# A change to a kernel

A Trainium2 kernel in raw Bass. Each change is traced through the code before it is run; then its result is given, and at the end why.

## The inputs

The reference program's inputs, by name, type and shape:

~~~text
x: float32 [4, 512, 128]
ctx_1024: float32 [4, 77, 128]
mask_1x1xSxS2_bk1: bool [1, 1, 512, 77]
g_xattn: float32 [2]
g_ffn: float32 [2]
L0_xattn_W_b: float32 [1, 128, 128]
L0_ffn_clip_x: float32 [1]
L0_ffn_clip_down: float32 [1]
L0_ffn_w_gate: float32 [352, 128]
L0_ffn_w_up: float32 [352, 128]
L0_ffn_w_down: float32 [128, 352]
L1_xattn_W_q: float32 [128, 128]
L1_xattn_W_k: float32 [128, 128]
L1_xattn_W_v: float32 [128, 128]
L1_xattn_W_o: float32 [128, 128]
L1_ffn_wqkv: float32 [24, 128]
L1_ffn_w1: float32 [8, 704, 128]
L1_ffn_w2: float32 [8, 128, 352]
~~~

## The kernel

This version passes the check below. Parts that the changes do not touch are left out, as marked.

~~~python
from contextlib import ExitStack
import numpy as np
import concourse.bass as bass
from concourse import mybir
F32, BF16, I8, I32, U32, U8 = (mybir.dt.float32, mybir.dt.bfloat16, mybir.dt.int8, mybir.dt.int32,
                               mybir.dt.uint32, mybir.dt.uint8)
ALU = mybir.AluOpType
ACT = mybir.ActivationFunctionType
AX = mybir.AxisListType
P = 128
EPS = 1e-5
QMAX = 127.0
# ... lines 13 to 15 left out
RSQRT_SEED = float(0x5F3759DF)
def flamingo_kernel(nc, x, ctx_rows, ctxT, mask, scal, wbT, w_gate, w_up, w_down,
                    wqT, wkT, wvT, woT, wqkvT, w1T, w2T, out):
    NB, S, D = x.shape
    KS = ctx_rows.shape[1]
    TB = S // P
    NT = NB * TB
    F = w_gate.shape[0]
    FC = [(c * P, min(P, F - c * P)) for c in range((F + P - 1) // P)]
    NF = len(FC)
    E = w1T.shape[0]
    H, DH = 16, 8
    HG = 32 // DH
    GC = HG * KS
    NG = H // HG
    HK = H * KS
    THIRD = (GC + 2) // 3
    HCH = [(g * GC + t * THIRD, min(THIRD, GC - t * THIRD)) for t in range(3) for g in range(NG)]
    HEADS = [(c0 // KS, (c0 + n - 1) // KS) for c0, n in HCH]
    NCH = len(HCH)
    HU = H // 2 * KS
    TOK = NB * S
    TILES_E = TOK // P
    NULL = E * TILES_E
# ... lines 40 to 45 stand in the diff
    KROWS = KM + KS
    HS = S // 2
    TR = NCH // NG
    NOWHERE = 2 * TOK
    tbl = nc.dram_tensor("expert_rows", ((NULL + 1) * P, ROW), F32, kind="Internal").ap()
    planes = nc.dram_tensor("expert_out", (2 * TOK, D), F32, kind="Internal").ap()
    ctx = ExitStack()
    with ctx:
        def sb(name, shape, dt=F32):
            return ctx.enter_context(nc.sbuf_tensor(name, shape, dt))
        def sem(name):
            return ctx.enter_context(nc.semaphore(name))
        duo = ctx.enter_context(nc.psum_tensor("duo", [P, 2, 512], F32))
# ... lines 59 to 67 stand in the diff
        ident = sb("ident", [P, P]); identb = sb("identb", [P, P], BF16)
        before = sb("before", [P, P], BF16); onesb = sb("onesb", [P, P], BF16); onesf = sb("onesf", [P, P])
        headof = sb("headof", [P, H]); tiny = sb("tiny", [P, 1]); headsel = sb("headsel", [P, HG])
        iota8 = sb("iota8", [P, TB, E])
        region = sb("region", [P, TB, E])
        tokid = sb("tokid", [P, 2, NT], I32)
        scl = sb("scl", [P, 6]); th = sb("th", [P, 6]); sg = sb("sg", [P, 2])
        wbT_s = sb("wbT_s", [P, P]); ctxT_s = sb("ctxT_s", [P, NB * KS]); ctxr = sb("ctxr", [KS, NB, D])
        mA = sb("mA", [P, NB * KS])
        nmA = sb("nmA", [P, NB, TB]); pA = sb("pA", [P, 2, TB, KS])
        sumA = sb("sumA", [P, NB, TB]); rA = sb("rA", [P, NB, TB])
        pTA = sb("pTA", [KS, 2, S])
        wgu = sb("wgu", [P, 2 * NF, D]); wam = sb("wam", [P, 2 * NF + 1]); wsc = sb("wsc", [P, 2 * NF + 1])
        winv = sb("winv", [P, 2 * NF + 1]); wq8 = sb("wq8", [P, 2 * NF, D], I8); wqb = sb("wqb", [P, 2 * NF, D], BF16)
        wguT = sb("wguT", [P, 2 * NF, P], BF16)
        wd = sb("wd", [P, F]); wd8 = sb("wd8", [P, F], I8); wdb = sb("wdb", [P, F], BF16)
        wdT = sb("wdT", [P, NF, P], BF16)
        wdrow = sb("wdrow", [P, P]); wdmul = sb("wdmul", [P, P])
        amx = sb("amx", [P, NB]); am1 = sb("am1", [P, 2]); amr = sb("amr", [1, 2])
        qs = sb("qs", [P, 2]); qi = sb("qi", [P, 2]); gus = sb("gus", [P, 2 * NF]); sdn = sb("sdn", [P, 1])
        h2T = sb("h2T", [P, NB, S]); h8 = sb("h8", [P, NB, S], I8); hb = sb("hb", [P, NB, S], BF16)
        sil = sb("sil", [P, 2, S]); amh = sb("amh", [P, NB, NF])
        NH = NB * NF * S
        space = sb("space", [P, max(NH + NH // 2 + NH // 4, 2 * NCH * S)])
        def part(at, words, pattern, dt=F32, **dims):
            v = space[:, at:at + words]
            return (v if dt == F32 else v.bitcast(dt)).rearrange(f"p ({pattern}) -> p {pattern}", **dims)
        hid = part(0, NH, "b c s", b=NB, c=NF)
        hidb = part(NH, NH // 2, "b c s", BF16, b=NB, c=NF)
        hid8 = part(NH + NH // 2, NH // 4, "b c s", I8, b=NB, c=NF)
# ... lines 98 to 111 stand in the diff
        LAP = NF * P - F
        F0 = [0, P, F - P]
        w1r = sb("w1r", [P, RING, 2 * F])
        w2_s = sb("w2_s", [P, E * NF * D])
        pay = sb("pay", [P, 2, 2, TB, ROW])
        mix = sb("mix", [P, TB, 3 * E]); qk = sb("qk", [P, TB, E, E]); qkm = sb("qkm", [P, TB, E])
        qks = sb("qks", [P, TB, E]); qkr = sb("qkr", [P, TB, E]); qkn = sb("qkn", [P, TB, E]); lg = sb("lg", [P, TB, E])
        top = sb("top", [P, TB, 8]); topi = sb("topi", [P, TB, 8], U32); topf = sb("topf", [P, TB, 2])
        oh = sb("oh", [P, 2, TB, E]); ohs = sb("ohs", [P, TB, E], BF16); prior = sb("prior", [P, NT + 1, E])
# ... lines 121 to 128 left out
        rowi = sb("rowi", [1, NTILE], I32); expi = sb("expi", [1, NTILE], I32)
        w2at = sb("w2at", [1, NTILE], I32)
# ... lines 131 to 133 left out
            used[0] += n
            names = "abcd"[:len(shape)]
            return part(used[0] - n, n, " ".join(names), **dict(zip(names, shape)))
        mpay, my, mhT = reuse(RING, ROW), reuse(RING, D), reuse(2, P)
# ... lines 138 to 153 stand in the diff
            sem(n) for n in ("am_ready", "amT_psum", "amr_ready", "amb_psum", "qscale_ready"))
        h8_ready, hb_ready, gu_psum, sil_ready, hid_ready = (
            sem(n) for n in ("h8_ready", "hb_ready", "gu_psum", "sil_ready", "hid_ready"))
        hid8_ready, hidb_ready, dn_psum, dn_ready = sem("hid8_ready"), sem("hidb_ready"), sem("dn_psum"), sem("dn_ready")
        q_psum, q_ready = sem("q_psum"), sem("q_ready")
        sC_psum, max_ready, split_ready, comb_psum, combT_ready, mneg_copied, pick_made = (
            sem(n) for n in ("sC_psum", "max_ready", "split_ready", "comb_psum", "combT_ready", "mneg_copied", "pick_made"))
        sT_psum, pT_ready, pv_psum, e_gate = sem("sT_psum"), sem("pT_ready"), sem("pv_psum"), sem("e_gate")
        ln_ready, rE_ready, oT_ready, wo_psum, xC_ready = (
            sem(n) for n in ("ln_ready", "rE_ready", "oT_ready", "wo_psum", "xC_ready"))
        mix_psum, qkm_ready, qke_ready, gd_ready, ge_ready, ohs_ready, rank_psum, slot_ready = (
            sem(n) for n in ("mix_psum", "qkm_ready", "qke_ready", "gd_ready", "ge_ready", "ohs_ready", "rank_psum", "slot_ready"))
        pay2_ready, mix_read, rank_read = sem("pay2_ready"), sem("mix_read"), sem("rank_read")
        blank_ready, tbl_blank, rows_sent = sem("blank_ready"), sem("tbl_blank"), [sem("rows_sent0"), sem("rows_sent1")]
        cnt_psum, turns_ready = sem("cnt_psum"), sem("turns_ready")
        e_load = [sem(f"e_load{i}") for i in range(RING)]
        e_scat = [sem(f"e_scat{i}") for i in range(RING)]
        e_hT_psum, e_hT, e_w1, e_sil, e_hid, e_w2, e_y = (
            sem(n) for n in ("e_hT_psum", "e_hT", "e_w1", "e_sil", "e_hid", "e_w2", "e_y"))
        lap_zero = sem("lap_zero")
        w1_load = [sem(f"w1_load{i}") for i in range(RING)]
        y_load = [sem("y_load0"), sem("y_load1")]
        out_ready, out_sent = sem("out_ready"), sem("out_sent")
# ... lines 177 to 186 left out
        quad_no = {q: n for n, q in enumerate(quads)}
        pairs = [wide[:, 0:2, :], wide[:, 2:4, :], duo[:]]
        def pair(kind, b, k, i):
            return pairs[(2 * quad_no[kind, b, k] + i) % 3]
        def emptied(place):
            kind, b, k = quads[place // 2]
            if kind == "max":
                return max_ready, 2 * (TB * b + k) + place % 2 + 1
# ... lines 195 to 200 stand in the diff
            return xs[:, b * TB:(b + 1) * TB, :]
# ... lines 202 to 213 stand in the diff
            sp.dma_start(wd[:], w_down).then_inc(ld_wb, 16)
            for t, w in ((wqT_s, wqT), (wkT_s, wkT), (wvT_s, wvT), (woT_s, woT), (wqkv_s, wqkvT)):
                sp.dma_start(t[:], w).then_inc(ld_wc, 16)
            sp.dma_start(msk[:], mask.rearrange("(j p) k -> p j k", p=P)).then_inc(ld_wc, 16)
            sp.wait_ge(va_ready, 1)
            sp.wait_ge(vblk_zero, 1)
            for c, (c0, n) in enumerate(HCH):
                for hd in range(HEADS[c][0], HEADS[c][1] + 1):
                    a, z = max(c0, hd * KS), min(c0 + n, (hd + 1) * KS)
                    l = hd % HG
                    sp.dma_start(vblk[a - c0:z - c0, c, :, l * DH:(l + 1) * DH],
                                 va[a - hd * KS:z - hd * KS, :, hd * DH:(hd + 1) * DH]).then_inc(vblk_ready, 16)
            w2v = w2_s[:].rearrange("p (e c d) -> p e c d", e=E, c=NF)
            for c, (f0, n) in enumerate(FC):
                sp.dma_start(w2v[P - n:P, :, c, :], w2T[:, f0:f0 + n, :].rearrange("e f d -> f e d")).then_inc(ld_exp, 16)
            def numbers(of, i, n, most):
                _, vs = nc.values_load_multi_w_load_instructions(
# ... lines 231 to 233 left out
            def load_w1(e, j):
                sp.dma_start(w1r[:, j, :], w1T[bass.ds(e, 1), :, :].rearrange("e d f -> d (e f)")).then_inc(w1_load[j], 16)
            def load_x(r, j):
                sp.dma_start(mpay[:, j, :], tbl[bass.ds(r, P), :]).then_inc(e_load[j], 16)
            sp.wait_ge(turns_ready, 1)
# ... lines 239 to 241 left out
            for k in range(2):
                sp.wait_ge(rows_sent[k], 16 * NT)
# ... lines 244 to 248 left out
            def next_loads(i, j, k, e, r):
                sp.wait_ge(e_w1, i - RING + 1)
                load_w1(e, j)
                sp.wait_ge(e_scat[j], 16 * k)
# ... lines 253 to 261 left out
            for j in range(RING):
                sp.wait_ge(e_scat[j], 16 * len(range(j, NTILE, RING)))
            for b in range(NB):
                if b >= 2:
                    sp.wait_ge(out_ready, b - 1)
                for k in range(2):
                    sp.dma_start(yb[:, b % 2, :, k, :], pl_v[k, b]).then_inc(y_load[b % 2], 16)
            for b in range(NB):
                sp.wait_ge(out_ready, b + 1)
                sp.dma_start(out_v[b], xb(b)).then_inc(out_sent, 16)
            sp.wait_ge(out_sent, 16 * NB)
        @block.gpsimd
        def _(pool):
            n_chain = [0]
            def link(ins):
                n_chain[0] += 1
                ins.then_inc(pool_chain, 1)
                pool.wait_ge(pool_chain, n_chain[0])
            link(pool.memset(ident[:], 0.0))
            link(pool.affine_select(out=ident[:], in_=ident[:], compare_op=ALU.not_equal, fill=1.0, base=0,
                                    pattern=[[-1, P]], channel_multiplier=1))
            pool.tensor_copy(identb[:], ident[:]).then_inc(ident_made, 1)
            pool.wait_ge(ident_made, 1)
            pool.memset(wgu[FC[-1][1]:, NF - 1::NF, :], 1.0).then_inc(pads_made, 1)
# ... lines 286 to 288 left out
            link(pool.affine_select(out=before[:], in_=onesf[:], compare_op=ALU.is_gt, fill=0.0, base=0,
                                    pattern=[[1, P]], channel_multiplier=-1))
            for t, p_, c_, n_ in ((headof, 1, -DH, H),):
                link(pool.memset(t[:], 1.0))
                link(pool.affine_select(out=t[:], in_=t[:], compare_op=ALU.is_ge, fill=0.0, base=0,
                                        pattern=[[c_, n_]], channel_multiplier=p_))
                link(pool.affine_select(out=t[:], in_=t[:], compare_op=ALU.is_ge, fill=0.0, base=DH - 1,
                                        pattern=[[-c_, n_]], channel_multiplier=-p_))
# ... lines 297 to 302 stand in the diff
                n = ((NULL + 1) // 3 + 2) // 3
# ... lines 304 to 348 stand in the diff
                pool.wait_ge(pay2_ready, b + 1)
                for j in range(TB):
                    for k in range(2):
                        t = b * TB + j
# ... lines 353 to 357 left out
            def scatter(i, j):
                pool.wait_ge(e_y, i + 1)
                pool.indirect_dma_start(planes, bass.IndirectOffsetOnAxis(ap=mpay[:, j, D:D + 1].bitcast(I32), axis=0),
# ... lines 361 to 363 left out
                scatter(i, i % RING)
        @block.scalar
        def _(act):
# ... lines 367 to 397 stand in the diff
                act.activation(hb[:, b, :], h8[:, b, :], ACT.Copy).then_inc(hb_ready, 1)
            for u in range(NB * NF):
                c, n = u % NF, FC[u % NF][1]
# ... lines 401 to 403 left out
                act.activation(sil[0:n, u % 2, :], wide[0:n, 2 * (u % 2), :], ACT.Silu, scale=gus[0:n, c:c + 1]).then_inc(sil_ready, 1)
            for b in range(NB):
                act.wait_ge(hid8_ready, b + 1)
                for c, (_, n) in enumerate(FC):
                    act.activation(hidb[0:n, b, c, :], hid8[0:n, b, c, :], ACT.Copy).then_inc(hidb_ready, 1)
            def copy_q(b):
                act.wait_ge(q_psum, b + 1)
                act.activation(qT[:, b, :], bank[1][:], ACT.Copy).then_inc(q_ready, 1)
# ... lines 412 to 414 left out
            def copy_comb(b):
                act.wait_ge(comb_psum, b + 1)
                act.activation(combT[0:KROWS, b % 2, :], bank[0][:].bitcast(BF16)[0:KROWS, 0:S], ACT.Copy).then_inc(combT_ready, 1)
            def expT(b, t, pair_no):
                if pair_no == 0:
                    act.wait_ge(sT_psum, TR * b + t + 1)
# ... lines 421 to 424 left out
                for i in range(2):
                    c = NG * t + 2 * pair_no + i
                    w = HCH[c][1]
                    act.activation(pT[0:w, (NCH * b + c) % (2 * NCH), :], pair("exp", b, t, pair_no)[0:w, i, :], ACT.Exp,
                                   scale=float(DH) ** -0.5).then_inc(pT_ready, 1)
            def recip(b, half):
# ... lines 431 to 434 left out
                act.activation(lnS[:, n % 2, :], obank(b, half)[:, HS:S], ACT.Ln, bias=tiny[:]).then_inc(ln_ready, 1)
                act.wait_ge(ln_ready, n + 1)
                act.activation(rE[:, n % 2, :], lnS[:, n % 2, :], ACT.Exp, scale=-1.0).then_inc(rE_ready, 1)
# ... lines 438 to 480 left out
            def e_copy_hT(i, p, buf=True):
# ... lines 482 to 484 left out
                act.activation(mhT[:, p, :], bank[3 * p][:, 0:P], ACT.Copy).then_inc(e_hT, 1)
# ... lines 486 to 506 left out
        def _(pe):
            def transpose_h(n, src):
                pe.wait_ge(h_ready, n + 1)
                if n >= 1:
                    pe.wait_ge(hT_ready, n)
                for j in range(TB):
# ... lines 513 to 531 stand in the diff
                for j in range(TB):
# ... lines 533 to 539 stand in the diff
                    ins = pe.matmul(bank[3][:, j * P:(j + 1) * P], pTA[:, b % 2, j * P:(j + 1) * P], ctxr[:, b, :])
                ins.then_inc(oA_psum, 1)
            def weights_B():
                pe.wait_ge(wq_ready, 1)
                for c in range(2 * NF):
                    pe.transpose(wide[:, 1, :].bitcast(BF16)[:, c * P:(c + 1) * P], wqb[:, c, :], identb[:])
# ... lines 546 to 576 stand in the diff
                pe.transpose(bank[1][0:1, 320:320 + P], am1[:, k:k + 1], ident[:]).then_inc(amT_psum, 1)
                pe.wait_ge(amr_ready, k + 1)
                pe.matmul(bank[1][:, 448:449], onesf[0:1, :], amr[0:1, k:k + 1]).then_inc(amb_psum, 1)
            column_max(0)
            for u in range(NB * NF):
                b, c = divmod(u, NF)
                n = FC[c][1]
# ... lines 584 to 589 stand in the diff
                    pe.wait_ge(hid_ready, u - 1)
                pe.matmul(wide[0:n, 2 * (u % 2), :], wguT[:, c, 0:n], hb[:, b, :])
                pe.matmul(wide[0:n, 2 * (u % 2) + 1, :], wguT[:, NF + c, 0:n], hb[:, b, :]).then_inc(gu_psum, 1)
# ... lines 593 to 609 left out
            def query(b):
# ... lines 611 to 613 left out
                pe.matmul(bank[1][:], wqT_s[:], hT[:, b % 2, :]).then_inc(q_psum, 1)
# ... lines 615 to 766 left out
            def places(i, n):
                _, vs = nc.values_load_multi_w_load_instructions(
# ... lines 769 to 790 left out
            pe.wait_ge(ld_exp, 16 * NF)
            pe.wait_ge(lap_zero, 1)
# ... lines 793 to 815 left out
        def _(dve):
            n_chain = [0]
            def link(ins):
# ... lines 819 to 839 stand in the diff
                for k in range(3):
                    link(dve.tensor_tensor(t, y, y, ALU.mult))
# ... lines 842 to 849 stand in the diff
                    ins = dve.tensor_scalar(dst[:, j, :], xs[:, (n % NB) * TB + j, :],
                                            mv[:, n, j, 0:1], rstd[:, n, j:j + 1], ALU.subtract, ALU.mult)
                ins.then_inc(h_ready, 1)
# ... lines 853 to 864 stand in the diff
                link(dve.reciprocal(rA[:, b, :], sumA[:, b, :]))
                if b == 0:
                    dve.wait_ge(gates_ready, 1)
                link(dve.tensor_scalar(rA[:, b, :], rA[:, b, :], th[:, 0:1], None, ALU.mult))
            def A3(b):
                dve.wait_ge(oA_psum, b + 1)
                for j in range(TB):
                    t = b * TB + j
                    ins = dve.scalar_tensor_tensor(out=xs[:, t, :], in0=bank[3][:, j * P:(j + 1) * P], scalar=rA[:, b, j:j + 1],
                                                   in1=xs[:, t, :], op0=ALU.mult, op1=ALU.add)
                ins.then_inc(xA_ready, 1)
                dve.wait_ge(xA_ready, b + 1)
                stats(NB + b)
            def A4(b):
                normalise(NB + b, h[:, b % 2])
                link(dve.tensor_reduce(amx[:, b:b + 1], h[:, b % 2], AX.XY, ALU.max, apply_absolute_value=True))
            def weights_B():
                dve.wait_ge(ld_wb, 80)
                dve.wait_ge(pads_made, 1)
                dve.tensor_reduce(wam[:, 0:2 * NF], wgu[:], AX.X, ALU.max, apply_absolute_value=True)
# ... lines 885 to 937 stand in the diff
                dve.wait_ge(amT_psum, k + 1)
                dve.tensor_reduce(amr[0:1, k:k + 1], bank[1][0:1, 320:320 + P], AX.X, ALU.max).then_inc(amr_ready, 1)
                dve.wait_ge(amb_psum, k + 1)
                link(dve.tensor_scalar(qs[:, k:k + 1], bank[1][:, 448:449], sg[:, k:k + 1], 1.0 / QMAX, ALU.mult, ALU.mult))
                link(dve.reciprocal(qi[:, k:k + 1], qs[:, k:k + 1]))
            link(dve.tensor_scalar(sg[:], th[:, 4:6], 0.5, 0.5, ALU.mult, ALU.add))
# ... lines 944 to 946 left out
            for b in range(NB):
                dve.wait_ge(hT_ready, NB + b + 1)
                dve.tensor_scalar(h8[:, b, :], h2T[:, b, :], qi[:, 0:1], None, ALU.mult).then_inc(h8_ready, 1)
# ... lines 950 to 966 left out
            def max_of(b, j):
                dve.wait_ge(sC_psum, TB * b + j + 1)
                for i in range(2):
                    dve.tensor_reduce(mC[:, b % 2, j, i * 2 * HG:(i + 1) * 2 * HG].rearrange("p (g l) -> p g l", g=2),
                                      pair("max", b, j, i)[:, :, 0:GC].rearrange("p g (l k) -> p g l k", l=HG),
                                      AX.X, ALU.max).then_inc(max_ready, 1)
            for b in range(NB + 1):
                if b < NB:
                    dve.wait_ge(dn_psum, b + 1)
                    dve.tensor_tensor(dn[:, b % 2], bank[2 + b % 2][:].rearrange("p (j d) -> p j d", j=TB),
                                      wdmul[:, None, :].broadcast_to([P, TB, D]), ALU.mult).then_inc(dn_ready, 1)
# ... lines 978 to 1177 left out
~~~

## The check

Each version is built for the chip and then run in the instruction-level simulator with its race detector on. The run must end, and the outputs must be finite and agree with the reference within bounds. A version can fail by a data race, a semaphore race, a deadlock, NaN or inf, wrong values, a read of memory that it has not written, or a refusal by the build. The simulator fills memory that was never written with NaN and refuses most reads of bytes that still belong to an earlier tile.

## Change 1, to the kernel above

~~~diff
--- before.py
+++ after.py
@@ -40,6 +40,7 @@
     NTILE = (2 * TOK + E * (P - 1)) // P
     ROW = D + 4
     RING = 8
+    WARM = 6
     LOOPS = (NTILE - 4) // RING
     NPART = 3
     KM = NPART * H
@@ -59,9 +60,9 @@
         bank = [ctx.enter_context(nc.psum_tensor(f"bank{i}", [P, 512], F32)) for i in range(2)] + [duo[:, 0, :], duo[:, 1, :]]
         wide = ctx.enter_context(nc.psum_tensor("wide", [P, 4, 512], F32))
         xs = sb("xs", [P, NT, D])
-        st = sb("st", [P, 2, TB, 6])
+        st = sb("st", [P, NB, TB, 6])
         mv = sb("mv", [P, 4 * NB, TB, 2])
-        rv = sb("rv", [P, NB, TB]); rt = sb("rt", [P, NB, TB]); rvp = sb("rvp", [P, TB]); rtp = sb("rtp", [P, TB])
+        rv = sb("rv", [P, NB, TB]); rt = sb("rt", [P, NB, TB]); rvp = sb("rvp", [P, NB - 1, TB]); rtp = sb("rtp", [P, NB - 1, TB])
         rstd = sb("rstd", [P, 4 * NB, TB])
         h = sb("h", [P, 2, TB, D])
         hT = sb("hT", [P, 2, S])
@@ -98,14 +99,14 @@
         pT = part(0, 2 * NCH * S, "c s", c=2 * NCH)
         dn = sb("dn", [P, 2, TB, D])
         wqT_s = sb("wqT_s", [P, P]); wkT_s = sb("wkT_s", [P, P]); wvT_s = sb("wvT_s", [P, P]); woT_s = sb("woT_s", [P, P])
-        kT = sb("kT", [P, NB * KS]); kblk = sb("kblk", [P, NB, GC])
+        kblk = sb("kblk", [P, NB, GC])
         va = sb("va", [KS, NB, D]); vblk = sb("vblk", [P, NCH, NB, HG * DH])
         msk = sb("msk", [P, TB, KS], U8); mneg = sb("mneg", [P, TB, KS], BF16)
         qT = h2T
         mC = sb("mC", [P, 2, TB, H]); mR = sb("mR", [P, TB, H])
         comb = sb("comb", [P, 2, TB, KROWS], BF16)
         combT = sb("combT", [P, 2, S], BF16)
-        pick = sb("pick", [P, H, KS], BF16)
+        pick = sb("pick", [P, H, KS], BF16); partof = sb("partof", [P, H])
         hones = sb("hones", [P, TR, HG * DH])
         lnS = sb("lnS", [P, 2, HS]); rE = sb("rE", [P, 2, HS]); rN = sb("rN", [P, 2, HS]); oT = sb("oT", [P, S])
         wqkv_s = sb("wqkv_s", [P, 3 * E])
@@ -138,16 +139,16 @@
         msil, mhidT = reuse(2, NF, P), reuse(2, NF, P)
         yb = reuse(2, TB, 2, D)
         ld_x = [sem(f"ld_x{b}") for b in range(NB)]
-        ld_ctx, ld_scal, ld_wb, ld_wc, ld_exp = sem("ld_ctx"), sem("ld_scal"), sem("ld_wb"), sem("ld_wc"), sem("ld_exp")
+        ld_ctx, ld_ctxr, ld_scal, ld_wb, ld_wc, ld_exp = sem("ld_ctx"), sem("ld_ctxr"), sem("ld_scal"), sem("ld_wb"), sem("ld_wc"), sem("ld_exp")
         ident_made, pads_made, consts_made = sem("ident_made"), sem("pads_made"), sem("consts_made")
         pool_chain, dve_chain, act_chain = sem("pool_chain"), sem("dve_chain"), sem("act_chain")
         stats_ready, rstd_ready, h_ready, hT_psum, hT_ready = (sem("stats_ready"), sem("rstd_ready"), sem("h_ready"),
                                                                sem("hT_psum"), sem("hT_ready"))
         gates_ready = sem("gates_ready")
         mA_psum, mA_ready = sem("mA_psum"), sem("mA_ready")
-        sA_psum, sA_sub, pA_ready, pTA_psum, pTA_ready, oA_psum, xA_ready = (
-            sem(n) for n in ("sA_psum", "sA_sub", "pA_ready", "pTA_psum", "pTA_ready", "oA_psum", "xA_ready"))
-        wq_ready, wT_psum, wT_ready, wdrow_psum = sem("wq_ready"), sem("wT_psum"), sem("wT_ready"), sem("wdrow_psum")
+        sA_psum, nmA_ready, pA_ready, pTA_psum, pTA_ready, oA_psum, xA_ready = (
+            sem(n) for n in ("sA_psum", "nmA_ready", "pA_ready", "pTA_psum", "pTA_ready", "oA_psum", "xA_ready"))
+        wq8_ready, wq_ready, wT_psum, wT_ready, wdrow_psum, hsel_ready = sem("wq8_ready"), sem("wq_ready"), sem("wT_psum"), sem("wT_ready"), sem("wdrow_psum"), sem("hsel_ready")
         kv_psum, kT_ready, va_ready, vblk_zero, vblk_ready, mneg_ready = (
             sem(n) for n in ("kv_psum", "kT_ready", "va_ready", "vblk_zero", "vblk_ready", "mneg_ready"))
         am_ready, amT_psum, amr_ready, amb_psum, qscale_ready = (
@@ -195,6 +196,9 @@
             return pT_ready, NG * (TR * b + k) + 2 * (place % 2 + 1)
         def obank(b, half):
             return bank[2] if b == NB - 1 and half else bank[1][:]
+        def sbank(b):
+            return wide[:, 3, :] if b % 2 else bank[1][:]
+        rsqrt_turns = [1] + [NB + b for b in range(NB - 1)] + list(range(2 * NB, 3 * NB + 2))
         def keys(t):
             return slice(THIRD * t, THIRD * t + HCH[NG * t][1])
         def xb(b):
@@ -202,12 +206,8 @@
         block = ctx.enter_context(nc.Block())
         @block.sync
         def _(sp):
-            sp.dma_start(wbT_s[:], wbT).then_inc(ld_ctx, 16)
-            sp.dma_start(ctxT_s[:], ctxT).then_inc(ld_ctx, 16)
             for b in range(NB):
                 sp.dma_start(xb(b), x_v[b]).then_inc(ld_x[b], 16)
-            sp.dma_start(scl[:], scal[None, :].broadcast_to([P, 6])).then_inc(ld_scal, 16)
-            sp.dma_start(ctxr[:], ctx_rows.rearrange("b k d -> k b d")).then_inc(ld_ctx, 16)
             for w, k in ((w_gate, 0), (w_up, NF)):
                 sp.dma_start(wgu[:, k:k + 2, :], w[0:2 * P, :].rearrange("(c p) d -> p c d", p=P)).then_inc(ld_wb, 16)
                 sp.dma_start(wgu[0:FC[-1][1], k + 2, :], w[2 * P:F, :]).then_inc(ld_wb, 16)
@@ -297,6 +297,38 @@
             link(pool.memset(tiny[:], TINY))
             pool.memset(onesb[:], 1.0).then_inc(consts_made, 1)
             pool.wait_ge(consts_made, 2)
+            pool.iota(iota8[:], [[0, TB], [1, E]], base=0, channel_multiplier=0, allow_small_or_imprecise_dtypes=True)
+            pool.iota(region[:], [[0, TB], [TILES_E * P, E]], base=0, channel_multiplier=0,
+                      allow_small_or_imprecise_dtypes=True)
+            pool.iota(tokid[:], [[TOK, 2], [P, NT]], base=0, channel_multiplier=1)
+            link(pool.memset(hones[:], 1.0))
+            hv = hones[:].rearrange("p t (l d) -> p t l d", l=HG)
+            link(pool.affine_select(out=hv, in_=hv, compare_op=ALU.is_ge, fill=0.0, base=0,
+                                    pattern=[[THIRD, TR], [-KS, HG], [0, DH]], channel_multiplier=1))
+            link(pool.affine_select(out=hv, in_=hv, compare_op=ALU.is_ge, fill=0.0, base=KS - 1,
+                                    pattern=[[-THIRD, TR], [KS, HG], [0, DH]], channel_multiplier=-1))
+            def rsqrt(n):
+                turn_ = rsqrt_turns.index(n) + 1
+                pool.wait_ge(stats_ready, turn_)
+                k = NB - 1 if n == 1 else 1
+                y, v, t = rstd[:, n:n + k, :], rvp[:, 0:k, :], rtp[:, 0:k, :]
+                link(pool.tensor_scalar(v, mv[:, n:n + k, :, 1], EPS, None, ALU.add))
+                link(pool.tensor_scalar(y.bitcast(I32), v.bitcast(I32), -0.5, RSQRT_SEED, ALU.mult, ALU.add))
+                for k in range(3):
+                    link(pool.tensor_tensor(t, y, y, ALU.mult))
+                    link(pool.tensor_tensor(t, t, v, ALU.mult))
+                    link(pool.tensor_scalar(t, t, -0.5, 1.5, ALU.mult, ALU.add))
+                    ins = pool.tensor_tensor(y, y, t, ALU.mult)
+                    if k < 2:
+                        link(ins)
+                ins.then_inc(rstd_ready, 1)
+                pool.wait_ge(rstd_ready, turn_)
+            for n in rsqrt_turns[0:NB]:
+                rsqrt(n)
+            link(pool.tensor_tensor(partof[:], ident[:, 0:H], ident[:, H:2 * H], ALU.add))
+            link(pool.tensor_tensor(partof[:], partof[:], ident[:, 2 * H:KM], ALU.add))
+            pool.tensor_tensor(pick[:], partof[:, :, None].broadcast_to([P, H, KS]),
+                               ident[:, None, KM:KROWS].broadcast_to([P, H, KS]), ALU.add).then_inc(pick_made, 1)
             link(pool.memset(blank[:], 0.0))
             link(pool.memset(blank[:, :, D:D + 1].bitcast(I32), NOWHERE))
             for k in range(3):
@@ -304,45 +336,13 @@
                 a, z = k * n, min((k + 1) * n, (NULL + 1) // 3)
                 pool.dma_start(tbl_v[:, a:z, :], blank[:].rearrange("p r c -> p (r c)")[:, None, :]
                                .broadcast_to([P, z - a, 3 * ROW])).then_inc(tbl_blank, 16)
-            pool.memset(vblk[:], 0.0).then_inc(vblk_zero, 1)
-            pool.memset(w2_s[0:LAP, :].rearrange("p (e c d) -> p e c d", e=E, c=NF)[:, :, NF - 1, :], 0.0).then_inc(lap_zero, 1)
-            pool.iota(iota8[:], [[0, TB], [1, E]], base=0, channel_multiplier=0, allow_small_or_imprecise_dtypes=True)
-            pool.iota(region[:], [[0, TB], [TILES_E * P, E]], base=0, channel_multiplier=0,
-                      allow_small_or_imprecise_dtypes=True)
-            pool.iota(tokid[:], [[TOK, 2], [P, NT]], base=0, channel_multiplier=1)
             pool.iota(turn[:], [[1, NTILE], [0, E]], base=0, channel_multiplier=0, allow_small_or_imprecise_dtypes=True)
             pool.memset(pay[:], 0.0)
             pool.memset(prior[:, 0, :], 0.0).then_inc(consts_made, 1)
-            def rsqrt(n):
-                pool.wait_ge(stats_ready, n - 2 * NB + 1)
-                y = rstd[:, n, :]
-                link(pool.tensor_scalar(rvp[:], mv[:, n, :, 1], EPS, None, ALU.add))
-                link(pool.tensor_scalar(y.bitcast(I32), rvp[:].bitcast(I32), -0.5, RSQRT_SEED, ALU.mult, ALU.add))
-                for k in range(3):
-                    link(pool.tensor_tensor(rtp[:], y, y, ALU.mult))
-                    link(pool.tensor_tensor(rtp[:], rtp[:], rvp[:], ALU.mult))
-                    link(pool.tensor_scalar(rtp[:], rtp[:], -0.5, 1.5, ALU.mult, ALU.add))
-                    ins = pool.tensor_tensor(y, y, rtp[:], ALU.mult)
-                    if k < 2:
-                        link(ins)
-                ins.then_inc(rstd_ready, 1)
-                pool.wait_ge(rstd_ready, n - 2 * NB + 1)
-            link(pool.memset(hones[:], 1.0))
-            hv = hones[:].rearrange("p t (l d) -> p t l d", l=HG)
-            link(pool.affine_select(out=hv, in_=hv, compare_op=ALU.is_ge, fill=0.0, base=0,
-                                    pattern=[[THIRD, TR], [-KS, HG], [0, DH]], channel_multiplier=1))
-            link(pool.affine_select(out=hv, in_=hv, compare_op=ALU.is_ge, fill=0.0, base=KS - 1,
-                                    pattern=[[-THIRD, TR], [KS, HG], [0, DH]], channel_multiplier=-1))
-            link(pool.memset(pick[:], 0.0))
-            for k in range(NPART):
-                link(pool.affine_select(out=pick[:], in_=pick[:], compare_op=ALU.not_equal, fill=1.0, base=k * H,
-                                        pattern=[[1, H], [0, KS]], channel_multiplier=-1))
-            pool.affine_select(out=pick[:], in_=pick[:], compare_op=ALU.not_equal, fill=1.0, base=KM,
-                               pattern=[[0, H], [1, KS]], channel_multiplier=-1).then_inc(pick_made, 1)
             pool.wait_ge(mneg_ready, 1)
             for k in range(2):
                 pool.tensor_copy(comb[:, k, :, KM:KROWS], mneg[:]).then_inc(mneg_copied, 1)
-            for n in range(2 * NB, 3 * NB + 2):
+            for n in rsqrt_turns[NB:]:
                 rsqrt(n)
             def send(b):
                 pool.wait_ge(slot_ready, b + 1)
@@ -367,31 +367,72 @@
             def copy_hT(n, dst):
                 act.wait_ge(hT_psum, n + 1)
                 act.activation(dst, bank[0][:], ACT.Copy).then_inc(hT_ready, 1)
+            act.dma_start(wbT_s[:], wbT).then_inc(ld_ctx, 16)
+            act.dma_start(ctxT_s[:], ctxT).then_inc(ld_ctx, 16)
+            act.dma_start(scl[:], scal[None, :].broadcast_to([P, 6])).then_inc(ld_scal, 16)
+            act.dma_start(ctxr[:], ctx_rows.rearrange("b k d -> k b d")).then_inc(ld_ctxr, 16)
+            act.wait_ge(ident_made, 1)
+            act.activation(vblk[:].rearrange("p c b d -> p c (b d)"), ident[:, None, :].broadcast_to([P, NCH, P]), ACT.Copy,
+                           scale=0.0).then_inc(vblk_zero, 1)
+            act.activation(w2_s[0:LAP, :].rearrange("p (e c d) -> p e c d", e=E, c=NF)[:, :, NF - 1, :],
+                           ident[0:LAP, None, :].broadcast_to([LAP, E, P]), ACT.Copy, scale=0.0).then_inc(lap_zero, 1)
             act.wait_ge(ld_scal, 16)
             act.activation(th[:, 0:4], scl[:, 0:4], ACT.Tanh).then_inc(act_chain, 1)
             act.activation(th[:, 4:6], scl[:, 4:6], ACT.Tanh, scale=0.5).then_inc(gates_ready, 1)
+            act.wait_ge(mA_psum, 1)
+            act.activation(mA[:], wide[:, 0, 0:NB * KS], ACT.Copy).then_inc(mA_ready, 1)
             def A0(b):
                 if b >= 2:
                     act.wait_ge(sA_psum, b - 1)
                 copy_hT(b, hT[:, b % 2, :])
             def A1(b):
-                act.wait_ge(sA_sub, b + 1)
-                act.activation(pA[:, b % 2], pA[:, b % 2], ACT.Exp).then_inc(pA_ready, 1)
+                act.wait_ge(nmA_ready, b + 1)
+                if b >= 2:
+                    act.wait_ge(pTA_psum, b - 1)
+                for j in range(TB):
+                    ins = act.activation(pA[:, b % 2, j, :], sbank(b)[:, j * KS:(j + 1) * KS], ACT.Exp, bias=nmA[:, b, j:j + 1])
+                ins.then_inc(pA_ready, 1)
             def A2(b):
                 act.wait_ge(pTA_psum, b + 1)
                 if b >= 2:
                     act.wait_ge(oA_psum, b - 1)
                 act.activation(pTA[:, b % 2, :], bank[2][0:KS, :], ACT.Copy).then_inc(pTA_ready, 1)
-            for b in range(2):
-                A0(b)
-            for s in range(NB + 1):
-                if s < NB:
-                    A1(s)
-                if s + 2 < NB:
-                    A0(s + 2)
-                if 0 <= s - 1 < NB:
-                    A2(s - 1)
-            for b in range(NB):
+            def weights_B():
+                act.wait_ge(wq8_ready, 1)
+                act.activation(wqb[:], wq8[:], ACT.Copy)
+                act.activation(wdb[:], wd8[:], ACT.Copy).then_inc(wq_ready, 1)
+                act.wait_ge(wT_psum, 1)
+                act.activation(wguT[:].rearrange("p c f -> p (c f)"), wide[:, 1, :].bitcast(BF16)[:, 0:2 * NF * P], ACT.Copy)
+                for c, (_, n) in enumerate(FC):
+                    act.activation(wdT[0:n, c, :], wide[0:n, 2, :].bitcast(BF16)[:, c * P:(c + 1) * P], ACT.Copy)
+                act.wait_ge(wdrow_psum, 1)
+                act.activation(wdrow[:], wide[:, 2, 2 * P:3 * P], ACT.Copy).then_inc(wT_ready, 1)
+            def weights_C():
+                act.wait_ge(kv_psum, 1)
+                act.wait_ge(hsel_ready, 1)
+                for l in range(HG):
+                    ins = act.activation(kblk[:, :, l * KS:(l + 1) * KS], wide[:, 0, 0:NB * KS].rearrange("p (b k) -> p b k", b=NB),
+                                         ACT.Copy, scale=headsel[:, l:l + 1])
+                ins.then_inc(kT_ready, 1)
+                act.wait_ge(kv_psum, 2)
+                act.activation(va[:], wide[0:KS, 3, :].rearrange("p (b d) -> p b d", b=NB), ACT.Copy).then_inc(va_ready, 1)
+            A0(0)
+            A1(0)
+            A0(1)
+            A2(0)
+            A0(2)
+            A0(3)
+            A1(1)
+            A2(1)
+            A1(2)
+            A1(3)
+            weights_B()
+            A2(2)
+            copy_hT(NB, h2T[:, 0, :])
+            A2(3)
+            copy_hT(NB + 1, h2T[:, 1, :])
+            weights_C()
+            for b in range(2, NB):
                 copy_hT(NB + b, h2T[:, b, :])
             for b in range(NB):
                 act.wait_ge(h8_ready, b + 1)
@@ -513,19 +554,29 @@
                     ins = pe.transpose(bank[0][:, j * P:(j + 1) * P], src[:, j, :], ident[:])
                 ins.then_inc(hT_psum, 1)
             pe.wait_ge(ident_made, 1)
-            pe.wait_ge(ld_ctx, 48)
+            def keep_warm(count):
+                for i in range(count):
+                    pe.matmul(wide[:, 0, 320:320 + P], identb[:], identb[:])
+            keep_warm(24)
+            pe.wait_ge(ld_ctx, 32)
             pe.matmul(wide[:, 0, 0:NB * KS], wbT_s[:], ctxT_s[:]).then_inc(mA_psum, 1)
+            keep_warm(24)
+            def A0(n):
+                keep_warm(WARM)
+                transpose_h(n, h[:, n % 2])
             def A1(b):
+                keep_warm(WARM)
                 pe.wait_ge(hT_ready, b + 1)
                 if b == 0:
                     pe.wait_ge(mA_ready, 1)
-                if b >= 1:
-                    pe.wait_ge(sA_sub, b)
-                for j in range(TB):
-                    ins = pe.matmul(bank[1][:, j * KS:(j + 1) * KS], hT[:, b % 2, j * P:(j + 1) * P],
+                if b >= 2:
+                    pe.wait_ge(pA_ready, b - 1)
+                for j in range(TB):
+                    ins = pe.matmul(sbank(b)[:, j * KS:(j + 1) * KS], hT[:, b % 2, j * P:(j + 1) * P],
                                     mA[:, b * KS:(b + 1) * KS])
                 ins.then_inc(sA_psum, 1)
             def A2(b):
+                keep_warm(WARM)
                 pe.wait_ge(pA_ready, b + 1)
                 if b >= 1:
                     pe.wait_ge(pTA_ready, b)
@@ -533,7 +584,10 @@
                     ins = pe.transpose(bank[2][0:KS, j * P:(j + 1) * P], pA[:, b % 2, j, :], ident[:])
                 ins.then_inc(pTA_psum, 1)
             def A3(b):
+                keep_warm(WARM)
                 pe.wait_ge(pTA_ready, b + 1)
+                if b == 0:
+                    pe.wait_ge(ld_ctxr, 16)
                 if b >= 1:
                     pe.wait_ge(xA_ready, b)
                 for j in range(TB):
@@ -546,31 +600,36 @@
                 for c, (f0, n) in enumerate(FC):
                     ins = pe.transpose(wide[0:n, 2, :].bitcast(BF16)[:, c * P:(c + 1) * P], wdb[:, f0:f0 + n], identb[:])
                 ins.then_inc(wT_psum, 1)
-                pe.matmul(wide[:, 3, 0:P], wsc[:, 2 * NF:2 * NF + 1].broadcast_to([P, P]), ident[:]).then_inc(wdrow_psum, 1)
+                pe.matmul(wide[:, 2, 2 * P:3 * P], wsc[:, 2 * NF:2 * NF + 1].broadcast_to([P, P]), ident[:]).then_inc(wdrow_psum, 1)
             def weights_C():
                 pe.wait_ge(ld_wc, 96)
-                pe.wait_ge(wT_ready, 1)
+                pe.wait_ge(pA_ready, NB)
                 pe.matmul(wide[:, 0, 0:NB * KS], wkT_s[:], ctxT_s[:]).then_inc(kv_psum, 1)
                 for b in range(NB):
-                    ins = pe.matmul(wide[0:KS, 1, b * P:(b + 1) * P], ctxT_s[:, b * KS:(b + 1) * KS], wvT_s[:])
+                    ins = pe.matmul(wide[0:KS, 3, b * P:(b + 1) * P], ctxT_s[:, b * KS:(b + 1) * KS], wvT_s[:])
                 ins.then_inc(kv_psum, 1)
-            for b in range(2):
-                transpose_h(b, h[:, b % 2])
-            for s in range(NB + 2):
-                if s < NB:
-                    A1(s)
-                if s + 2 < NB:
-                    transpose_h(s + 2, h[:, s % 2])
-                if 0 <= s - 2 < NB:
-                    A3(s - 2)
-                if 0 <= s - 1 < NB:
-                    A2(s - 1)
-                if s == NB - 1:
-                    weights_B()
-                if s == NB:
-                    weights_C()
-            for b in range(NB):
-                transpose_h(NB + b, h[:, b % 2])
+            A0(0)
+            A1(0)
+            A0(1)
+            A2(0)
+            A1(1)
+            A0(2)
+            A3(0)
+            A0(3)
+            A1(2)
+            A1(3)
+            A2(1)
+            A3(1)
+            weights_B()
+            A2(2)
+            A3(2)
+            A0(NB)
+            A2(3)
+            A3(3)
+            A0(NB + 1)
+            weights_C()
+            A0(NB + 2)
+            A0(NB + 3)
             def column_max(k):
                 pe.wait_ge(am_ready, k + 1)
                 pe.wait_ge(consts_made, 1)
@@ -584,6 +643,7 @@
                 if c == 0:
                     pe.wait_ge(hb_ready, b + 1)
                 if u == 0:
+                    pe.wait_ge(wT_ready, 1)
                     pe.wait_ge(va_ready, 1)
                     pe.wait_ge(kT_ready, 1)
                 if u >= 2:
@@ -819,21 +879,54 @@
                 n_chain[0] += 1
                 ins.then_inc(dve_chain, 1)
                 dve.wait_ge(dve_chain, n_chain[0])
+            def own_rsqrt(n):
+                return n == 0 or n == 2 * NB - 1 or n >= 3 * NB + 2
+            def bn_stat(n, j):
+                return dve.bn_stats(st[:, n % NB, j, :], xs[:, (n % NB) * TB + j, :])
+            def bn_sum(n, j):
+                return dve.bn_aggr(mv[:, n, j, :], st[:, n % NB, j, :])
             def stats(n):
                 for j in range(TB):
-                    ins = dve.bn_stats(st[:, n % 2, j, :], xs[:, (n % NB) * TB + j, :])
+                    ins = bn_stat(n, j)
                 link(ins)
                 for j in range(TB):
-                    ins = dve.bn_aggr(mv[:, n, j, :], st[:, n % 2, j, :])
-                if 2 * NB <= n < 3 * NB + 2:
-                    ins.then_inc(stats_ready, 1)
-                elif n >= 3 * NB:
+                    ins = bn_sum(n, j)
+                if own_rsqrt(n):
                     link(ins)
                     rsqrt(mv[:, n, :, 1], rstd[:, n, :], rv[:, 0], rt[:, 0])
-                elif n % NB == NB - 1:
-                    link(ins)
-                    n -= NB - 1
-                    rsqrt(mv[:, n:n + NB, :, 1], rstd[:, n:n + NB, :], rv[:], rt[:])
+                else:
+                    ins.then_inc(stats_ready, 1)
+            def first_stats():
+                dve.wait_ge(ld_x[0], 16)
+                for j in range(TB):
+                    ins = bn_stat(0, j)
+                link(ins)
+                for j in range(TB):
+                    ins = bn_sum(0, j)
+                link(ins)
+                at = [TB]
+                def link_over(ins):
+                    n_chain[0] += 1
+                    ins.then_inc(dve_chain, 1)
+                    n, j = divmod(at[0], TB)
+                    at[0] += 1
+                    if n < NB:
+                        if j == 0:
+                            dve.wait_ge(ld_x[n], 16)
+                        bn_stat(n, j)
+                    dve.wait_ge(dve_chain, n_chain[0])
+                y, v, t = rstd[:, 0, :], rv[:, 0], rt[:, 0]
+                link_over(dve.tensor_scalar(v, mv[:, 0, :, 1], EPS, None, ALU.add))
+                link_over(dve.tensor_scalar(y.bitcast(I32), v.bitcast(I32), -0.5, RSQRT_SEED, ALU.mult, ALU.add))
+                for k in range(3):
+                    link_over(dve.tensor_tensor(t, y, y, ALU.mult))
+                    link_over(dve.scalar_tensor_tensor(out=t, in0=t, scalar=-0.5, in1=v, op0=ALU.mult, op1=ALU.mult))
+                    link_over(dve.scalar_tensor_tensor(out=y, in0=t, scalar=1.5, in1=y, op0=ALU.add, op1=ALU.mult))
+                link(bn_stat(NB - 1, TB - 1))
+                for n in range(1, NB):
+                    for j in range(TB):
+                        ins = bn_sum(n, j)
+                ins.then_inc(stats_ready, 1)
             def rsqrt(var, y, v, t):
                 link(dve.tensor_scalar(v, var, EPS, None, ALU.add))
                 link(dve.tensor_scalar(y.bitcast(I32), v.bitcast(I32), -0.5, RSQRT_SEED, ALU.mult, ALU.add))
@@ -842,8 +935,8 @@
                     link(dve.scalar_tensor_tensor(out=t, in0=t, scalar=-0.5, in1=v, op0=ALU.mult, op1=ALU.mult))
                     link(dve.scalar_tensor_tensor(out=y, in0=t, scalar=1.5, in1=y, op0=ALU.add, op1=ALU.mult))
             def normalise(n, dst):
-                if 2 * NB <= n < 3 * NB + 2:
-                    dve.wait_ge(rstd_ready, n - 2 * NB + 1)
+                if not own_rsqrt(n):
+                    dve.wait_ge(rstd_ready, rsqrt_turns.index(1 if n < NB else n) + 1)
                 if n >= 2:
                     dve.wait_ge(hT_psum, n - 1)
                 for j in range(TB):
@@ -853,12 +946,8 @@
                 dve.wait_ge(h_ready, n + 1)
             def A1(b):
                 dve.wait_ge(sA_psum, b + 1)
-                s = bank[1][:, 0:TB * KS].rearrange("p (j k) -> p j k", k=KS)
-                link(dve.tensor_reduce(nmA[:, b, :], s, AX.X, ALU.max))
-                if b >= 2:
-                    dve.wait_ge(pTA_psum, b - 1)
-                dve.tensor_tensor(pA[:, b % 2], s, nmA[:, b, :, None].broadcast_to([P, TB, KS]),
-                                  ALU.subtract).then_inc(sA_sub, 1)
+                dve.tensor_reduce(nmA[:, b, :], sbank(b)[:, 0:TB * KS].rearrange("p (j k) -> p j k", k=KS), AX.X, ALU.max,
+                                  negate=True).then_inc(nmA_ready, 1)
             def A2(b):
                 dve.wait_ge(pA_ready, b + 1)
                 link(dve.tensor_reduce(sumA[:, b, :], pA[:, b % 2], AX.X, ALU.add))
@@ -885,53 +974,38 @@
                 link(dve.tensor_reduce(wam[:, 2 * NF:], wd[:], AX.X, ALU.max, apply_absolute_value=True))
                 link(dve.tensor_scalar(wsc[:], wam[:], 1.0 / QMAX, None, ALU.mult))
                 link(dve.reciprocal(winv[:], wsc[:]))
+            def weights_B2():
                 dve.tensor_tensor(wq8[:], wgu[:], winv[:, 0:2 * NF, None].broadcast_to([P, 2 * NF, D]), ALU.mult)
-                link(dve.tensor_scalar(wd8[:], wd[:], winv[:, 2 * NF:], None, ALU.mult))
-                dve.tensor_copy(wqb[:], wq8[:])
-                dve.tensor_copy(wdb[:], wd8[:]).then_inc(wq_ready, 1)
-            def weights_B2():
-                dve.wait_ge(wT_psum, 1)
-                dve.tensor_copy(wguT[:].rearrange("p c f -> p (c f)"), wide[:, 1, :].bitcast(BF16)[:, 0:2 * NF * P])
-                for c, (_, n) in enumerate(FC):
-                    dve.tensor_copy(wdT[0:n, c, :], wide[0:n, 2, :].bitcast(BF16)[:, c * P:(c + 1) * P])
-                dve.wait_ge(wdrow_psum, 1)
-                dve.tensor_copy(wdrow[:], wide[:, 3, 0:P]).then_inc(wT_ready, 1)
+                dve.tensor_scalar(wd8[:], wd[:], winv[:, 2 * NF:], None, ALU.mult).then_inc(wq8_ready, 1)
             def weights_C():
-                dve.wait_ge(kv_psum, 1)
                 dve.wait_ge(consts_made, 2)
-                dve.tensor_reduce(headsel[:], headof[:].rearrange("p (g l) -> p l g", g=NG), AX.X, ALU.add)
-                link(dve.tensor_copy(kT[:], wide[:, 0, 0:NB * KS]))
-                for l in range(HG):
-                    ins = dve.tensor_scalar(kblk[:, :, l * KS:(l + 1) * KS], kT[:].rearrange("p (b k) -> p b k", b=NB),
-                                            headsel[:, l:l + 1], None, ALU.mult)
-                ins.then_inc(kT_ready, 1)
-                dve.wait_ge(kv_psum, 2)
-                dve.tensor_copy(va[:], wide[0:KS, 1, :].rearrange("p (b d) -> p b d", b=NB)).then_inc(va_ready, 1)
+                dve.tensor_reduce(headsel[:], headof[:].rearrange("p (g l) -> p l g", g=NG), AX.X, ALU.add).then_inc(hsel_ready, 1)
+                dve.wait_ge(ld_wc, 96)
                 dve.tensor_scalar(mneg[:], msk[:], -BIG, None, ALU.mult).then_inc(mneg_ready, 1)
-            for b in range(NB):
-                dve.wait_ge(ld_x[b], 16)
-                stats(b)
-            dve.wait_ge(mA_psum, 1)
-            dve.tensor_copy(mA[:], wide[:, 0, 0:NB * KS]).then_inc(mA_ready, 1)
-            for b in range(2):
-                normalise(b, h[:, b % 2])
-            for s in range(NB + 2):
-                if s < NB:
-                    A1(s)
-                if s + 2 < NB:
-                    normalise(s + 2, h[:, s % 2])
-                if 0 <= s - 2 < NB:
-                    A3(s - 2)
-                if 0 <= s - 1 < NB:
-                    A2(s - 1)
-                if s == NB - 2:
-                    weights_B()
-                if s == NB - 1:
-                    weights_B2()
-                if s == NB:
-                    weights_C()
-            for b in range(NB):
-                A4(b)
+            first_stats()
+            normalise(0, h[:, 0])
+            weights_B()
+            A1(0)
+            normalise(1, h[:, 1])
+            normalise(2, h[:, 0])
+            A2(0)
+            normalise(3, h[:, 1])
+            A1(1)
+            A3(0)
+            A1(2)
+            A1(3)
+            weights_B2()
+            A2(1)
+            A3(1)
+            A2(2)
+            A4(0)
+            A3(2)
+            A2(3)
+            A4(1)
+            A3(3)
+            weights_C()
+            A4(2)
+            A4(3)
             def quant_scale(k, src):
                 link(dve.tensor_reduce(am1[:, k:k + 1], src, AX.XY if k else AX.X, ALU.max))
                 dve.sem_inc(am_ready, 1)
~~~

### Trace

1. Hunks, in the diff's order.
- Constants and buffers: `WARM = 6`; `st` gets NB slots; `rvp`, `rtp` get NB-1 rows; `kT` goes; `partof` comes. `pA` is not in the diff and stays `[P, 2, TB, KS]`.
- Semaphores: `sA_sub` becomes `nmA_ready`; `ld_ctxr`, `wq8_ready`, `hsel_ready` are new.
- `sbank(b)`: `wide[:, 3]` for odd b, `bank[1]` for even b. `rsqrt_turns` is new.
- SP loses four loads; Activation issues them.
- Pool: iotas, `hones` and a wider `rsqrt` move earlier; `pick` is built from `ident`; the `vblk` and `w2_s` memsets go.
- Activation: zeroes `vblk` and the `w2_s` lap, copies `mA`, does the biased Exp from PSUM, casts and copies the weights, makes `kblk` and `va`; the order is written out by hand.
- PE: `keep_warm` into `wide[:, 0, 320:448]`; new order; `wdrow` in `wide[:, 2, 256:384]`; `va` product in `wide[:, 3]`.
- DVE: `first_stats`, `own_rsqrt`, negated max, shorter weight steps, new order. The hand-written orders name batches 0 to 3, so NB = 4; `TB * P` = S fills one 512-column bank, so TB = 4.

2. Statistics. `first_stats` starts `at` at 4. `link_over` is called 2 + 3·3 = 11 times, covering indices 4 to 14; `link(bn_stat(NB - 1, TB - 1))` covers 15. All sixteen `st` entries exist before `bn_sum`. `rsqrt_turns` is [1, 4, 5, 6, 8, ..., 13]. Pool turn 1 covers rows 1 to 3 with k = 3, which fits `rvp`. `normalise(1..3)` waits `rstd_ready` 1; `normalise(4)` waits 2. Stats 7 and 14 onward are DVE's own. The later `stats_ready` increments come in the order 4, 5, 6, 8, ..., as the turns do. This closes.

3. New operands. `partof` sums ident columns 0:16, 16:32 and 32:48, giving 1 where p = h + 16k below 48; adding `ident[:, None, KM:KROWS]` gives the key rows, as the old selects did. `vblk` viewed as `p c (b d)` has 4·32 = 128 columns, matching `ident`. The lap rows `0:LAP` do not meet the DMA rows `P-n:P`, since P - n = LAP. Both zero fills read `ident` after `ident_made`. The `kblk` copy takes a `[P, 1]` scale, which the Trainium skill allows for ScalarE; its writer increments `hsel_ready`, which is waited for. Whether a left-out line still names `kT` cannot be seen.

4. Could the hand-written orders deadlock? Activation reaches A2(1) after A1(1) and waits `pTA_psum` 2. PE reaches A2(1) after A1(3), which needs `hT_ready` 4 (Activation A0(3), earlier) and `pA_ready` 2 (A1(1), earlier). DVE's A3(0) needs `oA_psum` 1, and PE's A3(0) precedes A1(2). PE `weights_B` needs `wq_ready`, from Activation after A1(3), whose `wq8_ready` comes from `weights_B2`, after DVE's A1(3). PE A0(4) needs `h_ready` 5 from DVE A4(0), which precedes DVE's A3(2). Pool waits `mneg_ready` only after turns 1, 4, 5 and 6, and `weights_C` on DVE needs no later turn. No cycle appears.

5. Score banks. PE A1(2) rewrites `bank[1]` after `pA_ready` 1, and A1(3) rewrites `wide[:, 3]` after `pA_ready` 2. Activation reads each bank after `nmA_ready`, and its `pA_ready` follows that read. DVE's max read ends before `nmA_ready`. PE's `va` product into `wide[:, 3]` waits `pA_ready` NB. The banks close.

6. The two `pA` slots. Slot b % 2 is written by Activation `act.activation(pA[:, b % 2, j, :], ...)`, read by PE's transpose in A2(b), and read by DVE's `tensor_reduce(sumA[:, b, :], pA[:, b % 2], ...)` in A2(b). Before reuse, Activation A1(b) waits `nmA_ready` b+1 and, for b >= 2, `pTA_psum` b-1. The second wait covers only PE's read. Does the first cover DVE's read?
- b = 2, slot 0: DVE runs A2(0), which is linked, before A1(2). `nmA_ready` 3 therefore implies the slot-0 sum is done. Closed.
- b = 3, slot 1: DVE's order is `A1(2)`, `A1(3)`, `weights_B2()`, `A2(1)`. `nmA_ready` 4 is sent by A1(3), before A2(1) has read slot 1. It does not cover that read.

7. Is there another edge that holds Activation A1(3) behind DVE A2(1)? Activation runs `A1(1) A2(1) A1(2) A1(3)`. A1(3) needs `nmA_ready` 4 and `pTA_psum` 2. PE increments `pTA_psum` to 2 in A2(1), which waits only `pA_ready` 2 and `pTA_ready` 1. A1(2) needs `nmA_ready` 3 and `pTA_psum` 1. None depends on DVE's A2(1). In the other direction, DVE A2(1) waits `pA_ready` 2, which batch 1 satisfies; it does not wait for batch 3. So Activation's write of batch 3 into `pA[:, 1]` and DVE's read of batch 1 from `pA[:, 1]` are unordered both ways.
The old code had an edge: DVE itself wrote `pA` in A1(b), and its order placed A2(b-2) before A1(b). Moving the writer to Activation and A2(1) behind A1(3) removes it.
The window is real. DVE spends `weights_B2` on 2·NF·D = 768 elements per partition, plus F more, before A2(1). Activation can finish A2(1) and A1(2) and begin A1(3) in that time. If it gets there first, `sumA[:, 1]` is batch 3's sum.

8. `keep_warm`. After `mA_psum`, PE issues `keep_warm(24)` into `wide[:, 0, 320:448]` while Activation may read `wide[:, 0, 0:NB * KS]` to make `mA`. No wait separates them, and the PSUM page says that a TensorE write and a ScalarE read in one bank and quadrant collide even at disjoint columns. The same holds after `weights_C`: `A0(NB + 2)` warms bank `wide[:, 0]` while Activation makes `kblk` from it.

9. `wdrow` in `wide[:, 2, 2 * P:3 * P]` is written after `wT_psum`, while Activation may read the `wdT` source in the same bank before it waits `wdrow_psum`. The columns are disjoint (bf16 0:384 is fp32 0:192), but the bank is shared. Whether the simulator flags same-bank accesses at disjoint columns is not shown, so steps 8 and 9 are supporting, not needed.

10. Weighing. The `pA[:, 1]` race of steps 6 and 7 is on the same bytes, with no semaphore path in either direction, on every schedule. The bank sharing of steps 8 and 9 comes under the same heading and may be met earlier. Wrong sums would be a consequence, but the race detector should speak first. The forecast is a data race, most surely between Activation's A1(3) write and DVE's A2(1) read.

Verdict before the run: it fails with a data race (chance of passing: 4 in 100).

### Result

The version failed with a data race.

~~~text
PsumBankConflict: PSUM bank conflict (core 0): Activation READ(wide) and the earlier PE WRITE(wide) both use PSUM bank 4, partitions 0-31, and nothing orders them: the earlier instruction is PE instruction #45 and engine Activation is only synchronized with PE instructions through #25.
Prior Instruction I-1508 :  PE Matmult out=[dt.float32@wide_set+320:[[2048, 128], [1, 128]]] in=[dt.bfloat16@identb_set:[[128, 128], [1, 128]], dt.bfloat16@identb_set:[[128, 128], [1, 128]]] start_tensor_calc=True stop_tensor_calc=True tile_size=(128, 128) tile_position=(0, 0) 
Current Instruction I-1056 : ACT Activation wait:S[mA_psum]>=1 out=[dt.float32@mA_set:[[308, 128], [1, 308]]] in=[dt.float32@wide_set:[[2048, 128], [1, 308]], 0, 1, 0] func=ActivationFunctionType.Copy  update:S[mA_ready]++1
~~~

## Trying a fix

Step 8 found it: PE #45 is a `keep_warm` matmul into `wide_set+320`, bank 4; Activation's `mA` copy waits only `mA_psum` 1, hence #25. Warming needs an idle bank, there and after `weights_C`. Steps 6, 7 and 9 name two further gaps, mended as well.

~~~diff
--- before.py
+++ after.py
@@ -404,7 +404,7 @@
                 act.wait_ge(wT_psum, 1)
                 act.activation(wguT[:].rearrange("p c f -> p (c f)"), wide[:, 1, :].bitcast(BF16)[:, 0:2 * NF * P], ACT.Copy)
+                act.wait_ge(wdrow_psum, 1)
                 for c, (_, n) in enumerate(FC):
                     act.activation(wdT[0:n, c, :], wide[0:n, 2, :].bitcast(BF16)[:, c * P:(c + 1) * P], ACT.Copy)
-                act.wait_ge(wdrow_psum, 1)
                 act.activation(wdrow[:], wide[:, 2, 2 * P:3 * P], ACT.Copy).then_inc(wT_ready, 1)
             def weights_C():
@@ -555,7 +555,8 @@
                 ins.then_inc(hT_psum, 1)
             pe.wait_ge(ident_made, 1)
+            warm = [1]
             def keep_warm(count):
                 for i in range(count):
-                    pe.matmul(wide[:, 0, 320:320 + P], identb[:], identb[:])
+                    pe.matmul(wide[:, warm[0], 320:320 + P], identb[:], identb[:])
             keep_warm(24)
             pe.wait_ge(ld_ctx, 32)
@@ -595,4 +596,5 @@
                 ins.then_inc(oA_psum, 1)
             def weights_B():
+                warm[0] = 0
                 pe.wait_ge(wq_ready, 1)
                 for c in range(2 * NF):
@@ -603,4 +605,5 @@
                 pe.matmul(wide[:, 2, 2 * P:3 * P], wsc[:, 2 * NF:2 * NF + 1].broadcast_to([P, P]), ident[:]).then_inc(wdrow_psum, 1)
             def weights_C():
+                warm[0] = 1
                 pe.wait_ge(ld_wc, 96)
                 pe.wait_ge(pA_ready, NB)
@@ -994,7 +997,7 @@
             A3(0)
             A1(2)
+            A2(1)
             A1(3)
             weights_B2()
-            A2(1)
             A3(1)
             A2(2)
~~~

Warming uses `wide[:, 1]` until `weights_B`, then `wide[:, 0]`, free since `mA_ready`, then `wide[:, 1]` again, whose read precedes `pTA_ready` 3. `wdrow_psum` now precedes every read of its bank. DVE's A2(1) needs only `pA_ready` 2, so moving it adds no cycle, and `nmA_ready` 4 covers its read. No memory is added. The left-out readers of `wdrow` and a further hidden fault are the main risk, but passing looks likelier. Chance of passing: 80 in 100.

The patched version passed the check.

The run confirms that the three mends together pass; none was tested alone, so the `pA` and `wdrow` hunks are not proven separately, and the patched version was not run on a chip. The patch cures the fault: the warm-ups stay, in idle banks. It gives up DVE's early A1(3), whose max now follows the sum of A2(1), and `wdT` reads before the `wdrow` matmul ends. The max already followed `pA_ready` 2, since PE's A1(3) waits for it. A third `pA` slot or more could mend the overwrite instead, at an SBUF cost.

## Why change 1 failed

The rule that decides the case comes from the PSUM page of the Trainium skill, and the checker applies it: two engines on one bank and 32-partition quadrant need an order between them, whatever the columns. Before the change no filler matmul stood between the product that makes `mA` and PE's wait for `mA_ready`, so nothing wrote its bank while it was being read.

A chip is exposed too whenever the two accesses overlap in time: the PSUM page measures `PSUM_COLLISION` for a TensorE write with a ScalarE read, and colliding reads mostly return wrong data.

The trace in hindsight. The outcome was reached with the wrong pair in front. Step 8 described the reported pair; step 9 called steps 8 and 9 "supporting, not needed", and step 10, though it allowed that the bank sharing "may be met earlier", forecast "most surely between Activation's A1(3) write and DVE's A2(1) read".

Steps 6 and 7 still stand from the code, though no run reported that overwrite. The patched version orders it by placing DVE's A2(1) before A1(3).

Step 9's doubt is settled: the checker does flag disjoint columns of one bank. By the same rule the `wdrow` sharing is a further conflict, which no run reported; the patched version waits `wdrow_psum` before Activation reads that bank. The `kblk` part of step 8 is gone there too, as the warm-ups leave `wide[:, 0]` at `weights_C`.

To carry over. When filler matmuls are added on PE, check that no ScalarE or VectorE instruction can be reading or writing the bank and quadrant they write, even at other columns, particularly just after the semaphore that releases that instruction.
